# A change to a kernel

A Trainium2 kernel in raw Bass. Each change is traced through the code before it is run; then its result is given, and at the end why.

## The inputs

From the reference program:

~~~python
kernel_name = 'mk_flamingo_gated_d1_seqx_r4_2958f5'
~~~

The reference program's inputs, by name, type and shape:

~~~text
x: float32 [16, 256, 256]
ctx_1024: float32 [16, 256, 256]
g_xattn: float32 [1]
g_ffn: float32 [1]
L0_xattn_igate_w: float32 [8, 768]
L0_xattn_igate_b: float32 [8]
L0_xattn_fgate_w: float32 [8, 768]
L0_xattn_fgate_b: float32 [8]
L0_xattn_ln_scale: float32 [256]
L0_ffn_gate_w: float32 [256, 8]
L0_ffn_ew1: float32 [8, 256, 512]
L0_ffn_ew2: float32 [8, 256, 512]
L0_ffn_ew3: float32 [8, 512, 256]
L0_ffn_sw1: float32 [256, 512]
L0_ffn_sw2: float32 [256, 512]
L0_ffn_sw3: float32 [512, 256]
~~~

## The kernel

This version passes the check below. Parts that the changes do not touch are left out, as marked.

~~~python
from contextlib import ExitStack
import concourse.bass as bass
from concourse import mybir
F32 = mybir.dt.float32
F16 = mybir.dt.float16
BF16 = mybir.dt.bfloat16
I32 = mybir.dt.int32
U32 = mybir.dt.uint32
ALU = mybir.AluOpType
ACT = mybir.ActivationFunctionType
AX = mybir.AxisListType
P = 128
LN_EPS = 1e-5
DEN_EPS = 1e-6
MASKED = -1e30
W_SCALE = 64.0
def at(n, count=1):
    return bass.ds(n, count)
def wait_from(eng, sem, value):
    if isinstance(value, int) and value <= 0:
        return
    eng.wait_ge(sem, value)
class Steps:
    def __init__(self, eng, sem, base=0):
        self.eng, self.sem, self.base, self.n = eng, sem, base, 0
    def then(self, instruction):
        instruction.then_inc(self.sem, 1)
        self.n += 1
        self.eng.wait_ge(self.sem, self.base + self.n)
def stepped(eng, unroll, total, step):
    for u in range(unroll):
        step(u, u, 0)
    with eng.Fori(1, total // unroll) as i:
        for u in range(unroll):
            step(unroll * i + u, u, i)
def looped(eng, unroll, first, end, step):
    with eng.Fori(0, (end - first) // unroll) as i:
        for u in range(unroll):
            step(unroll * i + (first + u), (first + u) % unroll, i + (first + u) // unroll)
def within(b, lag, batches):
    return not isinstance(b, int) or 0 <= b - lag < batches
def flamingo_block(nc, x, ctx_in, g_xattn, g_ffn, igate_w, igate_b, fgate_w, fgate_b, ln_scale,
                   gate_w, ew1, ew2, ew3, sw1, sw2, sw3, out):
    B, S, D = x.shape
    NH = igate_w.shape[0]
    DH = D // NH
    VW = DH + 2
    E = gate_w.shape[1]
    HID = ew1.shape[2]
    TPB = S // P
    TT = B * TPB
    C = D // P
    HPC = NH // C
    BH = B * NH
    DONE = TPB * (B - 3)
    assert BH == P and DH == 32 and HID == 4 * P and TPB == 2
    QK_SCALE = DH ** -0.5
    KH = HID // P
    PIECE = C * HID
    PIECES = 3 * (E + 1)
    TOP = 2
    NT = (TOP * TT * P + E * (P - 1)) // P
    PADS = E + NT - TOP * TT
    ROW = 2 * D + 32
    es = ExitStack()
    with es:
        def sb(name, shape, dt, stack=es):
            return stack.enter_context(nc.sbuf_tensor(name, shape, dt))
        def sem(name):
            return es.enter_context(nc.semaphore(name))
        x_v = x.rearrange("b (t p) d -> p (b t) d", p=P)
        c_v = ctx_in.rearrange("b (t p) d -> p (b t) d", p=P)
        out_v = out[0:TT * P, :].rearrange("(t p) d -> p t d", p=P)
        qk = nc.dram_tensor("qk_split", [B, 2, 2, NH, DH, S], F16, kind="Internal").ap()
        slots = nc.dram_tensor("slots", [(NT + PADS) * P, ROW // 2], U32, kind="Internal").ap()
        am = nc.dram_tensor("gate_parts", [3, 2, BH, S], BF16, kind="Internal").ap()
        ident = sb("ident", [P, P], F32)
        ident_h = sb("ident_h", [P, P], F16)
        earlier = sb("earlier", [P, P], BF16)
        ones_b = sb("ones_b", [P, P], BF16)
        pad_row = sb("pad_row", [P, ROW // 2], U32)
        xs = sb("xs", [P, TT, D], F32)
        stage = sb("stage", [P, 2, PIECE], F32)
        half = sb("half", [P, TT], F32)
        small = sb("small", [P, 7, TT], F32)
        mean = sb("mean", [P, TT], F32)
        rstd = sb("rstd", [P, TT], F32)
        stats = sb("stats", [P, TT, 6], F32)
        gains = sb("gains", [P, 2], F32)
        gains_in = sb("gains_in", [P, 2], F32)
        ps = es.enter_context(nc.psum_tensor("ps", [P, 8, 512], F32))
        early = ExitStack()
        with early:
            ln_gain = sb("ln_gain", [P, D], F32, early)
            ident_b = sb("ident_b", [P, P], BF16, early)
            causal = sb("causal", [P, P], BF16, early)
            v_ext = sb("v_ext", [P, 2, TT, NH, VW], F16, early)
            gw_rows = sb("gw_rows", [2 * NH, 3 * D], F32, early)
            gw_sum = sb("gw_sum", [P, 2, C, 2 * NH], F32, early)
            gw = sb("gw", [P, 2, 2, C, 2 * NH], F16, early)
            gw_tmp = sb("gw_tmp", [P, C, 2 * NH], F32, early)
            split = sb("split", [P, 4, 2, 2, C, S], F16, early)
            g_tok = sb("g_tok", [P, TPB, 2, BH], F32, early)
            bias = sb("bias", [P, 2, NH], F32, early)
            ones = sb("ones", [P, S], F32, early)
            zf = sb("zf", [P, S], F32, early)
            zt = sb("zt", [P, S], F32, early)
            lf = sb("lf", [P, S], F32, early)
            cs = sb("cs", [P, S], F32, early)
            am32 = sb("am32", [P, 2, S], F32, early)
            am_r = sb("am_r", [P, 2, S], F32, early)
            am_p = sb("am_p", [P, 3, 2, S], BF16, early)
            nd = sb("nd", [P, S], F32, early)
            en_h = sb("en_h", [P, S], F32, early)
            en = sb("en", [P, TPB, BH], F32, early)
            ks = sb("ks", [3 * DH, 2, NH, S], F16, early)
            qs = sb("qs", [3 * DH, 2, NH, S], F16, early)
            a_rows = sb("a_rows", [6, 2, NH, S], BF16, early)
            m_rows = sb("m_rows", [6, 2, NH, S], BF16, early)
            loading = ExitStack()
            with loading:
                c_raw = sb("c_raw", [P, 8, TPB, D], F32, loading)
                qn = sb("qn", [P, 2, TPB, D], F32, loading)
            decay = sb("decay", [P, 2, 2, 3 * P], F32, early)
            cmat = sb("cmat", [P, 2, 2, 3 * P], F32, early)
            c16 = sb("c16", [P, NH // 2, 2, 2, 3 * P], F16, early)
            den = sb("den", [P, 2, 2, TPB, NH // 2], F32, early)
            h_bn = sb("h_bn", [P, 2, TPB, 6], F32, early)
            h_mv = sb("h_mv", [P, 2, TPB, 2], F32, early)
            h_scale = sb("h_scale", [P, 2, TPB], F32, early)
            eps = sb("eps", [P, TPB], F32, early)
            hbuf = sb("hbuf", [P, TT, D], F32, early)
        w16 = sb("w16", [P, PIECES, 2, PIECE], F16)
        xr_w = sb("xr", [P, TT, ROW // 2], U32)
        xr = xr_w[:].bitcast(F16)
        xt = sb("xt", [P, 2, 2 * D], F16)
        slot_i = sb("slot_i", [P, TOP, TT], U32)
        tile_e = sb("tile_e", [P, NT], I32)
        pad_slot = sb("pad_slot", [P, PADS], U32)
        normal_rows = ExitStack()
        with normal_rows:
            xn = sb("xn", [P, 4, D], F32, normal_rows)
        act_g = sb("act_g", [P, HID], F32)
        hid = sb("hid", [P, HID], F32)
        hid_t = sb("hid_t", [P, 2, HID], F16)
        y = sb("y", [P, 2, D], F32)
        row_t = [xt[:, 0], xt[:, 1], hid_t[:, 0], hid_t[:, 1]]
        routing = ExitStack()
        with routing:
            rg = sb("rg", [P, C, E], F32, routing)
            rg16 = sb("rg16", [P, 2, C, E], F16, routing)
            lg = sb("lg", [P, TT, E], F32, routing)
            hot = sb("hot", [P, TOP, TT, E], F32, routing)
            hot_b = sb("hot_b", [P, TT, E], BF16, routing)
            pos = sb("pos", [P, TT, E], F32, routing)
            cum = sb("cum", [P, TT, E], F32, routing)
            top = sb("top", [P, 8, TT], F32, routing)
            slot_f = sb("slot_f", [P, TOP, TT], F32, routing)
            per_e = sb("per_e", [P, 4, E], F32, routing)
            past = sb("past", [P, NT, E], F32, routing)
            tile_f = sb("tile_f", [P, NT], F32, routing)
            count_i = sb("count_i", [P, NT], I32, routing)
            count_f = sb("count_f", [P, NT], F32, routing)
            rev = sb("rev", [P, E], F32, routing)
            thresh = sb("thresh", [P, TT], F32, routing)
            ones_t = sb("ones_t", [P, TT], F32, routing)
            own_f = sb("own_f", [P, 1], F32, routing)
            spare_f = sb("spare_f", [P, PADS], F32, routing)
            pad_f = sb("pad_f", [P, 2, PADS], F32, routing)
            pad_end = sb("pad_end", [P, PADS], F32, routing)
            tmp = past[:, 0:TT]
            fill = lg[:].rearrange("p t e -> p (t e)").rearrange("p (e t) -> p e t", e=E)
        rows_w = sb("rows", [P, 4, ROW // 2], U32)
        rows = rows_w[:].bitcast(F16)
        meta = xr_w[:, :, D:ROW // 2].bitcast(F32)
        gates_ps = ps[:, 4, :].rearrange("p (t g n) -> p t g n", t=TPB, g=2)
        x_in = [sem(f"x_in{u}") for u in range(4)]
        c_in = [sem(f"c_in{u}") for u in range(8)]
        gw_in, vec_in = sem("gw_in"), sem("vec_in")
        consts, pool_step, half_set = sem("consts"), sem("pool_step"), sem("half_set")
        gw_tr, gw_ready = sem("gw_tr"), sem("gw_ready")
        var_ready, rstd_ready = sem("var_ready"), sem("rstd_ready")
        qn_ready, q_tr, k_tr, hi_ready, lo_ready = (sem(n) for n in ("qn_ready", "q_tr", "k_tr", "hi_ready", "lo_ready"))
        split_out = [sem(f"split_out{u}") for u in range(4)]
        gates_done, v_ready = sem("gates_done"), sem("v_ready")
        g_copied, g_tr, exp_ready, ln_ready, nabs_ready = (
            sem(n) for n in ("g_copied", "g_tr", "exp_ready", "ln_ready", "nabs_ready"))
        nd_ready, en_ready, en_tr, en_tok = (sem(n) for n in ("nd_ready", "en_ready", "en_tr", "en_tok"))
        am_ready, am_out = sem("am_ready"), sem("am_out")
        dve_step, x_stats_done, division, residual_added = (
            sem(n) for n in ("dve_step", "x_stats_done", "division", "residual_added"))
        heads_in = [sem(f"heads_in{u}") for u in range(2)]
        arg_ready, s_ready, decay_ready, c_ready, c_hi, c_lo, h_ready, h_read = (
            sem(n) for n in ("arg_ready", "s_ready", "decay_ready", "c_ready", "c_hi", "c_lo", "h_ready", "h_read"))
        gain_set, v_hi = sem("gain_set"), sem("v_hi")
        h_stats, h_mv_ready, h_var, h_rstd, h_gained, x1_stats = (
            sem(n) for n in ("h_stats", "h_mv_ready", "h_var", "h_rstd", "h_gained", "x1_stats"))
        tanh_ready = sem("tanh_ready")
        pad_set, pad_out = sem("pad_set"), sem("pad_out")
        rg_in, rg_ready, numbers = sem("rg_in"), sem("rg_ready"), sem("numbers")
        xn_ready, xhi_ready, xlo_ready, row_tr, row_copied, logits_done = (
            sem(n) for n in ("xn_ready", "xhi_ready", "xlo_ready", "row_tr", "row_copied", "logits_done"))
        lg_read, gap_ready, gap_exp, hot_ready, ranks_done = (
            sem(n) for n in ("lg_read", "gap_ready", "gap_exp", "hot_ready", "ranks_done"))
        routed, meta_set, scattered = sem("routed"), sem("meta_set"), sem("scattered")
        stage_in = [sem(f"stage_in{u}") for u in range(2)]
        rows_in = [sem(f"rows_in{u}") for u in range(4)]
        piece_hi, piece_lo = sem("piece_hi"), sem("piece_lo")
        x_tr, xt_ready, up1, up2, silu, hid_ready, hid_tr, hid_hi, hid_lo, down_done = (
            sem(n) for n in ("x_tr", "xt_ready", "up1", "up2", "silu", "hid_ready", "hid_tr", "hid_hi", "hid_lo",
                             "down_done"))
        y_ready, y_out = sem("y_ready"), [sem(f"y_out{u}") for u in range(2)]
        ye_ready, add_turn, added = sem("ye_ready"), sem("add_turn"), sem("added")
        block = es.enter_context(nc.Block())
        @block.sync
        def _(sp):
            def load_x(b, u, i):
                wait_from(sp, x_in[u], 16 * i)
                sp.dma_start(xs[:, at(TPB * b, TPB)], x_v[:, at(TPB * b, TPB)]).then_inc(x_in[u], 16)
            def load_ctx(b, u, i):
                wait_from(sp, k_tr, b - 7)
                wait_from(sp, v_ready, b - 7)
                sp.dma_start(c_raw[:, u], c_v[:, at(TPB * b, TPB)]).then_inc(c_in[u], 16)
            stepped(sp, 4, B, load_x)
            stepped(sp, 8, B, load_ctx)
            for u in range(4):
                sp.wait_ge(split_out[u], 16 * (B // 4))
            def load_qk(b, u):
                for dst, which, parts in ((qs, 0, (0, 1, 0)), (ks, 1, (0, 0, 1))):
                    for r, part in enumerate(parts):
                        sp.dma_start(dst[DH * r:DH * (r + 1), u],
                                     qk[at(b), which, part].rearrange("o h d s -> d (o h) s")).then_inc(heads_in[u], 16)
            def load_gates(b, u):
                sp.dma_start(m_rows[0:3, u], am[:, 0, at(NH * b, NH), :]).then_inc(heads_in[u], 16)
                sp.dma_start(a_rows[3:6, u], am[:, 1, at(NH * b, NH), :]).then_inc(heads_in[u], 16)
            def load_heads(b, u, i):
                sp.wait_ge(s_ready, NH * (b - 1))
                load_qk(b, u)
                load_gates(b, u)
            for b in range(2):
                load_qk(b, b)
            sp.wait_ge(am_ready, 1)
            sp.dma_start(am.rearrange("a k n s -> n a k s"), am_p[:]).then_inc(am_out, 16)
            sp.wait_ge(am_out, 16)
            for b in range(2):
                load_gates(b, b)
            looped(sp, 2, 2, B, load_heads)
            def load_piece(src, slot):
                sp.dma_start(stage[:, slot], src).then_inc(stage_in[slot], 16)
            def expert_piece(e, m):
                w, chunks = ((ew1, C), (ew2, C), (ew3, KH))[m]
                return w[at(e)].rearrange("e (c p) n -> p (e c) n", c=chunks)
            shared_pieces = [w.rearrange("(c p) n -> p c n", p=P) for w in (sw1, sw2, sw3)]
            for k in range(2):
                load_piece(shared_pieces[k], k)
            sp.wait_ge(h_ready, NH // 2 * B)
            sp.wait_ge(residual_added, B)
            for c in range(C):
                sp.dma_start(rg[:, c], gate_w[P * c:P * (c + 1), :]).then_inc(rg_in, 16)
            sp.wait_ge(piece_lo, 1)
            load_piece(shared_pieces[2], 0)
            for k in (3, 4):
                sp.wait_ge(piece_lo, k - 1)
                load_piece(expert_piece(0, k - 3), k % 2)
            def store_shared(n, p):
                sp.wait_ge(y_ready, n + 1)
                sp.dma_start(out_v[:, at(n)], y[:, p:p + 1]).then_inc(y_out[p], 16)
            def shared_turn(n, u, e, m):
                store_shared(n - 1, (u - 1) % 2)
                sp.wait_ge(piece_lo, n + 3)
                load_piece(expert_piece(e, m), u % 2)
            with sp.Fori(0, 3) as i:
                for u in range(6):
                    shared_turn(6 * i + (u + 1), u + 1, 2 * i + (u + 2) // 3, (u + 2) % 3)
            for n in range(19, PIECES - 4):
                shared_turn(n, n, (n + 1) // 3, (n + 1) % 3)
            for n in range(PIECES - 4, TT - 1):
                store_shared(n - 1, (n - 1) % 2)
            sp.wait_ge(scattered, 16 * (TOP * TT + PADS))
            def load_rows(k, u, i):
                wait_from(sp, added, 16 * (k - 3))
                sp.dma_start(rows_w[:, u], slots[at(P * k, P), :]).then_inc(rows_in[u], 16)
            for k in range(4):
                load_rows(k, k, 0)
            for n in (TT - 2, TT - 1):
                store_shared(n, n % 2)
            looped(sp, 4, 4, NT - 3, load_rows)
            for k in range(NT - 3, NT):
                load_rows(k, k % 4, k // 4)
            sp.wait_ge(added, 16 * NT)
        @block.gpsimd
        def _(pool):
            order = Steps(pool, pool_step)
            order.then(nc.gpsimd.memset(ident[:], 0.0))
            order.then(nc.gpsimd.affine_select(out=ident[:], in_=ident[:], compare_op=ALU.not_equal, fill=1.0,
                                               base=0, pattern=[[-1, P]], channel_multiplier=1))
            nc.gpsimd.tensor_copy(ident_h[:], ident[:])
            order.then(nc.gpsimd.memset(causal[:], 0.0))
            order.then(nc.gpsimd.affine_select(out=causal[:], in_=causal[:], compare_op=ALU.is_ge, fill=MASKED,
                                               base=0, pattern=[[1, P]], channel_multiplier=-1))
            nc.gpsimd.memset(ones[:], 1.0)
            nc.gpsimd.tensor_copy(ident_b[:], ident[:]).then_inc(consts, 1)
            order.then(nc.gpsimd.memset(earlier[:], 1.0))
            order.then(nc.gpsimd.affine_select(out=earlier[:], in_=earlier[:], compare_op=ALU.is_ge, fill=0.0,
                                               base=-1, pattern=[[1, P]], channel_multiplier=-1))
            nc.gpsimd.memset(ones_b[:], 1.0)
            order.then(nc.gpsimd.memset(pad_row[:], 0))
            nc.gpsimd.iota(pad_row[:, D + E:D + E + 1].bitcast(I32), pattern=[[0, 1]], base=TT * P,
                           channel_multiplier=1).then_inc(pad_set, 1)
            nc.gpsimd.memset(eps[:], LN_EPS)
            nc.gpsimd.memset(half[:], -0.5).then_inc(half_set, 1)
            pool.wait_ge(half_set, 1)
            nc.gpsimd.memset(a_rows[:], 1.0)
            nc.gpsimd.memset(m_rows[:], 1.0)
            nc.gpsimd.memset(v_ext[:, 0, :, :, DH:VW], 1.0)
            nc.gpsimd.memset(v_ext[:, 1, :, :, DH:VW], 0.0).then_inc(consts, 1)
            def reciprocal_root(n, tiles):
                pool.wait_ge(var_ready, n)
                nc.gpsimd.tensor_tensor(rstd[:, tiles], small[:, 6, tiles], half[:, tiles], ALU.pow).then_inc(rstd_ready, 1)
            reciprocal_root(1, slice(0, TT // 2))
            reciprocal_root(2, slice(TT // 2, TT))
            def values(b, u, i):
                v = c_raw[:, u].rearrange("p t (h d) -> p t h d", h=NH)
                v_high, v_low = (v_ext[:, k, at(TPB * b, TPB), :, 0:DH] for k in range(2))
                pool.wait_ge(v_hi, b + 1)
                nc.gpsimd.tensor_tensor(v_low, v, v_high, ALU.subtract).then_inc(v_ready, 1)
            stepped(pool, 8, B, values)
            pool.wait_ge(pad_set, 1)
            pool.dma_start(out[TT * P:TT * P + P, :], pad_row[:, 0:D].bitcast(F32)).then_inc(pad_out, 16)
            def mixed_low(b, u, i):
                for pair in range(NH // 2):
                    if within(b, 0, B):
                        pool.wait_ge(c_hi, NH // 2 * b + pair + 1)
                        nc.gpsimd.tensor_tensor(c16[:, pair, 1], cmat[:, pair % 2], c16[:, pair, 0],
                                                ALU.subtract).then_inc(c_lo, 1)
                    if pair == 1 and within(b, 2, B):
                        head_scale(b - 2, u)
            def head_scale(b, slot):
                pool.wait_ge(h_mv_ready, b + 1)
                nc.gpsimd.tensor_tensor(h_scale[:, slot], h_mv[:, slot, :, 1], eps[:], ALU.add).then_inc(h_var, 1)
                pool.wait_ge(h_var, b + 1)
                nc.gpsimd.tensor_tensor(h_scale[:, slot], h_scale[:, slot], half[:, 0:TPB], ALU.pow).then_inc(h_rstd, 1)
            for b in range(2):
                mixed_low(b, b, 0)
            looped(pool, 2, 2, B, mixed_low)
            mixed_low(B, 0, 0)
            reciprocal_root(3, slice(0, DONE))
            mixed_low(B + 1, 1, 0)
            pool.wait_ge(h_ready, NH // 2 * B)
            pool.wait_ge(residual_added, B)
            reciprocal_root(4, slice(DONE, TT))
            def number(dst, columns, pattern, base):
                order.then(nc.gpsimd.iota(count_i[:, 0:columns], pattern=pattern, base=base, channel_multiplier=0))
                order.then(nc.gpsimd.tensor_copy(dst, count_i[:, 0:columns]))
            number(rev[:], E, [[-1, E]], E)
            number(thresh[:], TT, [[P, TT]], 0)
            number(count_f[:], NT, [[1, NT]], 0)
            order.then(nc.gpsimd.iota(count_i[:, 0:1], pattern=[[0, 1]], base=0, channel_multiplier=1))
            order.then(nc.gpsimd.tensor_copy(own_f[:], count_i[:, 0:1]))
            order.then(nc.gpsimd.iota(count_i[:, 0:PADS], pattern=[[P, PADS]], base=NT * P, channel_multiplier=1))
            order.then(nc.gpsimd.tensor_copy(spare_f[:], count_i[:, 0:PADS]))
            nc.gpsimd.memset(pad_end[:], float(NT * P))
            nc.gpsimd.memset(ones_t[:], 1.0).then_inc(numbers, 1)
            order.then(nc.gpsimd.memset(meta, 0.0))
            nc.gpsimd.iota(xr_w[:, :, D + E:D + E + 1].bitcast(I32), pattern=[[P, TT], [0, 1]], base=0,
                           channel_multiplier=1).then_inc(meta_set, 1)
            pool.wait_ge(routed, 1)
            pool.wait_ge(meta_set, 2)
            pool.wait_ge(pad_out, 16)
            for k in range(TOP):
                for t in range(TT):
                    nc.gpsimd.indirect_dma_start(
                        out=slots, out_offset=bass.IndirectOffsetOnAxis(ap=slot_i[:, k, t:t + 1], axis=0),
                        in_=xr_w[:, t, :], in_offset=None).then_inc(scattered, 16)
            pool.wait_ge(routed, 3)
            for c in range(PADS):
                nc.gpsimd.indirect_dma_start(
                    out=slots, out_offset=bass.IndirectOffsetOnAxis(ap=pad_slot[:, c:c + 1], axis=0),
                    in_=pad_row[:], in_offset=None).then_inc(scattered, 16)
            for p in range(2):
                pool.wait_ge(y_out[p], 16 * TT // 2)
            def add_rows(k, u, i):
                pool.wait_ge(ye_ready, k + 1)
                wait_from(pool, added, 16 * k)
                pool.sem_inc(add_turn, 1)
                nc.gpsimd.indirect_dma_start(
                    out=out, out_offset=bass.IndirectOffsetOnAxis(
                        ap=rows_w[:, u, D + E:D + E + 1], axis=0),
                    in_=y[:, u % 2], in_offset=None, compute_op=ALU.add).then_inc(added, 16)
            for k in range(4):
                add_rows(k, k, 0)
            looped(pool, 4, 4, NT - 3, add_rows)
            for k in range(NT - 3, NT):
                add_rows(k, k % 4, k // 4)
        @block.scalar
        def _(act):
            act.dma_start(gw_rows[0:NH, :], igate_w).then_inc(gw_in, 16)
            act.dma_start(gw_rows[NH:2 * NH, :], fgate_w).then_inc(gw_in, 16)
            act.dma_start(gains_in[:, 0:1], g_xattn.unsqueeze(0).partition_broadcast(P)).then_inc(vec_in, 16)
            act.dma_start(gains_in[:, 1:2], g_ffn.unsqueeze(0).partition_broadcast(P)).then_inc(vec_in, 16)
            act.dma_start(ln_gain[:], ln_scale.unsqueeze(0).partition_broadcast(P)).then_inc(vec_in, 16)
            act.dma_start(bias[:, 0, :], igate_b.unsqueeze(0).partition_broadcast(P)).then_inc(vec_in, 16)
            act.dma_start(bias[:, 1, :], fgate_b.unsqueeze(0).partition_broadcast(P)).then_inc(vec_in, 16)
            act.wait_ge(vec_in, 16 * 5)
            nc.scalar.activation(gains[:], gains_in[:], ACT.Tanh).then_inc(tanh_ready, 1)
            def store_split(b, u):
                act.wait_ge(lo_ready, 2 * b + 2)
                act.dma_start(qk[at(b)].rearrange("o w l (c g) d s -> (g d) (o w l) c s", c=C),
                              split[:, u].rearrange("p w l c s -> p (w l) c s")).then_inc(split_out[u], 16)
            def high(b, u, i):
                p = u % 2
                wait_from(act, split_out[u % 4], 16 * (2 * i + u // 4))
                wait_from(act, gates_done, b - 3)
                act.wait_ge(q_tr, b + 1)
                nc.scalar.activation(split[:, u % 4, 0, 0], ps[:, p], ACT.Copy).then_inc(hi_ready, 1)
                act.wait_ge(k_tr, b + 1)
                nc.scalar.activation(split[:, u % 4, 1, 0], ps[:, 2 + p], ACT.Copy).then_inc(hi_ready, 1)
                act.wait_ge(c_in[u], 16 * i + 16)
                nc.scalar.activation(v_ext[:, 0, at(TPB * b, TPB), :, 0:DH],
                                     c_raw[:, u].rearrange("p t (h d) -> p t h d", h=NH), ACT.Copy).then_inc(v_hi, 1)
                if not isinstance(b, int) or b > 0:
                    store_split(b - 1, (u - 1) % 4)
            stepped(act, 8, B, high)
            store_split(B - 1, 3)
            act.wait_ge(nabs_ready, 1)
            nc.scalar.activation(zt[:], zt[:], ACT.Exp).then_inc(exp_ready, 1)
            act.wait_ge(exp_ready, 1)
            nc.scalar.activation(zt[:], zt[:], ACT.Ln, bias=1.0).then_inc(ln_ready, 1)
            act.wait_ge(nd_ready, 1)
            nc.scalar.activation(en_h[:], nd[:], ACT.Exp, scale=-1.0).then_inc(en_ready, 1)
            def decays(n, q):
                act.wait_ge(arg_ready, n + 1)
                wait_from(act, c_ready, 2 * (n - 1))
                nc.scalar.activation(decay[:, q], ps[:, 2 * q:2 * q + 2, 0:3 * P], ACT.Exp).then_inc(decay_ready, 1)
            def mixed_high(n, pair):
                act.wait_ge(c_ready, 2 * n + 2)
                wait_from(act, h_ready, n - 3)
                nc.scalar.activation(c16[:, pair, 0], cmat[:, pair % 2], ACT.Copy).then_inc(c_hi, 1)
            def decays_and_high(b, u, i):
                for pair in range(NH // 2):
                    n = NH // 2 * b + pair
                    decays(n, pair % 2)
                    if within(b, 0 if pair else 1, B):
                        mixed_high(n - 1, (pair - 1) % (NH // 2))
            for b in range(2):
                decays_and_high(b, b, 0)
            looped(act, 2, 2, B, decays_and_high)
            mixed_high(NH // 2 * B - 1, NH // 2 - 1)
            def piece_high(k, slot, turn):
                act.wait_ge(stage_in[slot], 16 * turn + 16)
                nc.scalar.activation(w16[:, at(k), 0].rearrange("p o n -> p (o n)"), stage[:, slot], ACT.Copy,
                                     scale=W_SCALE).then_inc(piece_hi, 1)
            def copy_rows(n, u):
                act.wait_ge(row_tr, n + 1)
                wait_from(act, logits_done, n - 3)
                nc.scalar.activation(row_t[u % 4], ps[:, u % 4, 0:D].bitcast(F16), ACT.Copy).then_inc(row_copied, 1)
            def row_high(n, u, i):
                act.wait_ge(xn_ready, n + 1)
                nc.scalar.activation(xr[:, at(n), 0:D].rearrange("p o d -> p (o d)"), xn[:, u % 4],
                                     ACT.Copy).then_inc(xhi_ready, 1)
                if not isinstance(n, int) or n > 2:
                    copy_rows(n - 3, (u - 3) % 4)
                if isinstance(n, int) and n == 7:
                    piece_high(2, 0, 1)
            act.wait_ge(residual_added, B)
            for k in range(2):
                piece_high(k, k, 0)
            stepped(act, 8, TT, row_high)
            for n in range(TT - 3, TT):
                copy_rows(n, n % 4)
            act.wait_ge(logits_done, TT)
            def copy_x(n, p):
                act.wait_ge(x_tr, n + 1)
                wait_from(act, up2, n - 1)
                nc.scalar.activation(xt[:, p], ps[:, 7, 0:D].bitcast(F16), ACT.Copy).then_inc(xt_ready, 1)
            def gate_silu(n, p):
                act.wait_ge(up1, n + 1)
                wait_from(act, hid_ready, n)
                nc.scalar.activation(act_g[:], ps[:, p], ACT.Silu, scale=1.0 / W_SCALE).then_inc(silu, 1)
            def hid_high(n, p):
                act.wait_ge(hid_tr, n + 1)
                wait_from(act, down_done, n)
                nc.scalar.activation(hid_t[:, 0], ps[:, 4], ACT.Copy).then_inc(hid_hi, 1)
            def expert_y(k, u, i):
                e = act.value_load(tile_e[0:1, at(k)], min_val=0, max_val=E - 1)
                act.wait_ge(down_done, TT + k + 1)
                act.wait_ge(rows_in[u], 16 * i + 16)
                if isinstance(k, int) and k < 2:
                    act.wait_ge(y_out[k], 16 * (TT // 2))
                wait_from(act, added, 16 * (k - 1))
                nc.scalar.activation(y[:, u % 2], ps[:, 5, 0:D], ACT.Copy,
                                     scale=rows_w[:, u, D:D + E].bitcast(F32)[:, at(e)]).then_inc(ye_ready, 1)
            def shared_step(n, p, half, with_piece=True):
                gate_silu(n, p)
                copy_x(n + 1, 1 - p)
                hid_high(n, p)
                if with_piece:
                    piece_high(n + 2, p, half + 1)
            copy_x(0, 0)
            gate_silu(0, 0)
            copy_x(1, 1)
            act.wait_ge(gap_ready, 1)
            nc.scalar.activation(top[:, 4], top[:, 3], ACT.Exp, scale=1.0 / W_SCALE).then_inc(gap_exp, 1)
            hid_high(0, 0)
            shared_step(1, 1, 0)
            shared_step(2, 0, 1)
            looped(act, 2, 3, PIECES - 2, shared_step)
            looped(act, 2, PIECES - 2, TT - 1, lambda n, p, half: shared_step(n, p, half, False))
            shared_step(TT - 1, 1, 0, False)
            def expert_step(k, u, i, last=False):
                gate_silu(TT + k, u % 2)
                if not last:
                    copy_x(TT + k + 1, 1 - u % 2)
                if not isinstance(k, int) or k > 0:
                    expert_y(k - 1, (u - 1) % 4, i if u else i - 1)
                hid_high(TT + k, u % 2)
# ... lines 517 to 523 left out
        def _(dve):
            order = Steps(dve, dve_step)
            def layer_stats(tiles):
                me, mo, ve, vo = (stats[:, tiles, k] for k in (1, 4, 2, 5))
                s = small[:, :, tiles]
                nc.vector.tensor_tensor(s[:, 0], me, mo, ALU.add)
                nc.vector.tensor_tensor(s[:, 1], me, mo, ALU.subtract)
                order.then(nc.vector.tensor_tensor(s[:, 2], ve, vo, ALU.add))
                nc.vector.tensor_scalar(mean[:, tiles], s[:, 0], 0.5, None, ALU.mult)
                order.then(nc.vector.scalar_tensor_tensor(s[:, 3], s[:, 1], 0.25, s[:, 1], ALU.mult, ALU.mult))
                order.then(nc.vector.scalar_tensor_tensor(s[:, 4], s[:, 2], 1.0 / D, s[:, 3], ALU.mult, ALU.add))
                nc.vector.tensor_scalar(s[:, 6], s[:, 4], LN_EPS, None, ALU.add).then_inc(var_ready, 1)
            def gate_weights():
                dve.wait_ge(gw_tr, 1)
                wt = ps[:, 5, 0:6 * 2 * NH].rearrange("p (k n) -> p k n", k=6)
                nc.vector.tensor_scalar(gw_sum[:, 0], wt[:, 0:2], W_SCALE, None, ALU.mult)
                order.then(nc.vector.tensor_scalar(gw_tmp[:], wt[:, 2:4], W_SCALE, None, ALU.mult))
                order.then(nc.vector.scalar_tensor_tensor(gw_sum[:, 1], wt[:, 4:6], W_SCALE, gw_tmp[:], ALU.mult,
                                                          ALU.add))
                order.then(nc.vector.tensor_copy(gw[:, :, 0], gw_sum[:]))
                nc.vector.tensor_tensor(gw[:, :, 1], gw_sum[:], gw[:, :, 0], ALU.subtract).then_inc(gw_ready, 1)
            def x_stats(b, u, i):
                dve.wait_ge(x_in[u], 16 * i + 16)
                for t in range(TPB):
                    last = nc.vector.bn_stats(stats[:, at(TPB * b + t)], xs[:, at(TPB * b + t)])
                last.then_inc(x_stats_done, 1)
# ... lines 550 to 555 left out
            def queries(b, u, i):
                p = u % 2
                wait_from(dve, q_tr, b - 1)
                for t in range(TPB):
                    n = TPB * b + t
                    last = nc.vector.tensor_scalar(qn[:, p, t], xs[:, at(n)].rearrange("p o d -> p (o d)"),
                                                   mean[:, at(n)], rstd[:, at(n)], ALU.subtract, ALU.mult)
                last.then_inc(qn_ready, 1)
            def low(b, u, i):
                p = u % 2
                for w in range(2):
                    dve.wait_ge(hi_ready, 2 * b + w + 1)
                    nc.vector.tensor_tensor(split[:, u, w, 1].rearrange("p c s -> p (c s)"), ps[:, 2 * w + p],
                                            split[:, u, w, 0].rearrange("p c s -> p (c s)"),
                                            ALU.subtract).then_inc(lo_ready, 1)
            def queries_and_low(b, u, i):
                queries(b + 1, u + 1, i)
                low(b, u, i)
# ... lines 574 to 615 left out
            def mix(n, q, j):
                if j == 0:
                    dve.wait_ge(decay_ready, n + 1)
                    wait_from(dve, c_lo, n - 1)
                dve.wait_ge(s_ready, 2 * n + j + 1)
                nc.vector.scalar_tensor_tensor(cmat[:, q, j], ps[:, 4 + j, 0:3 * P], QK_SCALE, decay[:, q, j],
                                               ALU.mult, ALU.mult).then_inc(c_ready, 1)
            def divide(b, side, part):
                m = 2 * b + side
                h_ps = ps[:, 6 + side, 0:TPB * (NH // 2) * (DH + 1)].rearrange("p (t h e) -> p t h e", t=TPB, h=NH // 2)
                if part == 0:
                    dve.wait_ge(h_ready, 2 * (m + 1))
                    nc.vector.tensor_copy(den[:, side, 0], h_ps[:, :, :, DH]).then_inc(division, 1)
                elif part == 1:
                    dve.wait_ge(division, 4 * m + 1)
# ... lines 631 to 637 left out
                else:
# ... lines 639 to 641 left out
                    h_sb = hbuf[:, at(TPB * b, TPB)].rearrange("p t (h d) -> p t h d", h=NH)
                    nc.vector.tensor_tensor(h_sb[:, :, NH // 2 * side:NH // 2 * (side + 1)], h_ps[:, :, :, 0:DH],
                                            den[:, side, 1].unsqueeze(3).broadcast_to([P, TPB, NH // 2, DH]),
                                            ALU.mult).then_inc(h_read, 1)
            def head_stats(b, slot):
                for t in range(TPB):
                    last = nc.vector.bn_stats(h_bn[:, slot, t], hbuf[:, at(TPB * b + t)].rearrange("p o d -> p (o d)"))
                last.then_inc(h_stats, 1)
            def head_mean_var(b, slot):
                for t in range(TPB):
                    last = nc.vector.bn_aggr(h_mv[:, slot, t], h_bn[:, slot, t])
                last.then_inc(h_mv_ready, 1)
            def gain(b, slot):
                dve.wait_ge(h_mv_ready, b + 1)
                for t in range(TPB):
                    h_n = hbuf[:, at(TPB * b + t)].rearrange("p o d -> p (o d)")
                    nc.vector.scalar_tensor_tensor(h_n, h_n, h_mv[:, slot, t, 0:1], ln_gain[:], ALU.subtract,
                                                   ALU.mult).then_inc(h_gained, 1)
            def residual(b, slot, t):
                dve.wait_ge(h_gained, TPB * b + t + 1)
                if t == 0:
                    dve.wait_ge(h_rstd, b + 1)
                h_n, x_n = (a[:, at(TPB * b + t)].rearrange("p o d -> p (o d)") for a in (hbuf, xs))
                done = nc.vector.scalar_tensor_tensor(x_n, h_n, h_scale[:, slot, t:t + 1], x_n, ALU.mult, ALU.add)
                if t == TPB - 1:
                    done.then_inc(residual_added, 1)
            def residual_stats(b, t):
                done = nc.vector.bn_stats(stats[:, at(TPB * b + t)], xs[:, at(TPB * b + t)])
                if t == TPB - 1:
                    done.then_inc(x1_stats, 1)
# ... lines 672 to 706 left out
            def piece_low(k, slot):
                dve.wait_ge(piece_hi, k + 1)
                nc.vector.scalar_tensor_tensor(
                    w16[:, at(k), 1].rearrange("p o n -> p (o n)"), stage[:, slot], W_SCALE,
                    w16[:, at(k), 0].rearrange("p o n -> p (o n)"), ALU.mult, ALU.subtract).then_inc(piece_lo, 1)
# ... lines 712 to 714 left out
            def row_low(n, u):
                dve.wait_ge(xhi_ready, n + 1)
                nc.vector.tensor_tensor(xr[:, at(n), D:2 * D].rearrange("p o d -> p (o d)"), xn[:, u % 4],
                                        xr[:, at(n), 0:D].rearrange("p o d -> p (o d)"), ALU.subtract).then_inc(xlo_ready, 1)
# ... lines 719 to 743 left out
            def pick(k, values, best):
                order.then(nc.vector.tensor_reduce(top[:, best], values[:], AX.X, ALU.max))
                order.then(nc.vector.tensor_tensor(tmp[:], values[:], by_tile(top[:, best]), ALU.is_equal))
                order.then(nc.vector.tensor_tensor(tmp[:], tmp[:], by_expert(rev[:]), ALU.mult))
                order.then(nc.vector.tensor_reduce(top[:, 2], tmp[:], AX.X, ALU.max))
                order.then(nc.vector.tensor_tensor(hot[:, k], tmp[:], by_tile(top[:, 2]), ALU.is_equal))
# ... lines 750 to 754 left out
            def softmax_weights():
                dve.wait_ge(gap_exp, 1)
                order.then(nc.vector.tensor_scalar(top[:, 5], top[:, 4], 1.0, None, ALU.add))
                order.then(nc.vector.reciprocal(top[:, 6], top[:, 5]))
                order.then(nc.vector.tensor_scalar(top[:, 6], top[:, 6], gains[:, 1:2], None, ALU.mult))
                order.then(nc.vector.tensor_tensor(top[:, 7], top[:, 4], top[:, 6], ALU.mult))
            def expert_weights():
                order.then(nc.vector.tensor_tensor(tmp[:], hot[:, 0], by_tile(top[:, 6]), ALU.mult))
                order.then(nc.vector.tensor_tensor(pos[:], hot[:, 1], by_tile(top[:, 7]), ALU.mult))
                dve.wait_ge(meta_set, 1)
                nc.vector.tensor_tensor(meta[:, :, 0:E], tmp[:], pos[:], ALU.add).then_inc(meta_set, 1)
            def routing_ranks():
                dve.wait_ge(ranks_done, 1)
                before = ps[:, 6, 0:TT * E].rearrange("p (t e) -> p t e", e=E)
                totals = ps[:, 6, TT * E:2 * TT * E].rearrange("p (t e) -> p t e", e=E)
                for e in range(E):
                    last = nc.vector.tensor_tensor_scan(cum[:, :, e], ones_t[:], totals[:, :, e], 0.0, ALU.mult, ALU.add)
                order.then(last)
                order.then(nc.vector.tensor_tensor(pos[:], cum[:], totals, ALU.subtract))
                order.then(nc.vector.tensor_tensor(pos[:], pos[:], before, ALU.add))
            def expert_starts():
                order.then(nc.vector.tensor_tensor(fill[:], cum[:, TT - 1, :].unsqueeze(2).broadcast_to([P, E, TT]),
                                                   thresh[:].unsqueeze(1).broadcast_to([P, E, TT]), ALU.is_gt))
                order.then(nc.vector.tensor_reduce(per_e[:, 0], fill[:], AX.X, ALU.add))
                order.then(nc.vector.tensor_tensor_scan(per_e[:, 1], ones_t[:, 0:E], per_e[:, 0], 0.0, ALU.mult, ALU.add))
                order.then(nc.vector.tensor_tensor(per_e[:, 2], per_e[:, 1], per_e[:, 0], ALU.subtract))
                order.then(nc.vector.tensor_scalar(per_e[:, 3], per_e[:, 2], float(P), None, ALU.mult))
                order.then(nc.vector.tensor_tensor(pos[:], pos[:], by_expert(per_e[:, 3]), ALU.add))
            def pick_slot(k):
                order.then(nc.vector.tensor_tensor(tmp[:], pos[:], hot[:, k], ALU.mult))
                order.then(nc.vector.tensor_reduce(slot_f[:, k], tmp[:], AX.X, ALU.add))
            def both_slots():
                pick_slot(0)
                pick_slot(1)
                nc.vector.tensor_copy(slot_i[:], slot_f[:]).then_inc(routed, 1)
            def routing_tiles():
                order.then(nc.vector.tensor_tensor(past[:], count_f[:].unsqueeze(2).broadcast_to([P, NT, E]),
                                                   per_e[:, 1].unsqueeze(1).broadcast_to([P, NT, E]), ALU.is_ge))
                order.then(nc.vector.tensor_reduce(tile_f[:], past[:], AX.X, ALU.add))
                order.then(nc.vector.tensor_scalar(tile_f[:], tile_f[:], float(E - 1), None, ALU.min))
                nc.vector.tensor_copy(tile_e[:], tile_f[:]).then_inc(routed, 1)
            def routing_pads():
                order.then(nc.vector.tensor_scalar(pad_end[:, 0:E], per_e[:, 1], float(P), None, ALU.mult))
                nc.vector.tensor_tensor(pad_f[:, 0, 0:E], per_e[:, 3], cum[:, TT - 1], ALU.add)
                order.then(nc.vector.tensor_scalar(pad_f[:, 0, E:PADS], thresh[:, 0:PADS - E], pad_end[:, E - 1:E],
                                                   None, ALU.add))
                order.then(nc.vector.tensor_scalar(pad_f[:, 0], pad_f[:, 0], own_f[:, 0:1], None, ALU.add))
                order.then(nc.vector.tensor_tensor(pad_f[:, 1], pad_f[:, 0], pad_end[:], ALU.is_lt))
                order.then(nc.vector.tensor_tensor(pad_f[:, 0], pad_f[:, 0], spare_f[:], ALU.subtract))
                order.then(nc.vector.tensor_tensor(pad_f[:, 0], pad_f[:, 0], pad_f[:, 1], ALU.mult))
                order.then(nc.vector.tensor_tensor(pad_f[:, 0], pad_f[:, 0], spare_f[:], ALU.add))
                nc.vector.tensor_copy(pad_slot[:], pad_f[:, 0]).then_inc(routed, 1)
            def hid_product(n, p):
                dve.wait_ge(silu, n + 1)
                dve.wait_ge(up2, n + 1)
                wait_from(dve, hid_tr, n)
                nc.vector.tensor_tensor(hid[:], act_g[:], ps[:, 2 + p], ALU.mult).then_inc(hid_ready, 1)
            def hid_low(n, p):
                dve.wait_ge(hid_hi, n + 1)
                nc.vector.tensor_tensor(hid_t[:, 1], ps[:, 4], hid_t[:, 0], ALU.subtract).then_inc(hid_lo, 1)
            def shared_y(n, p, half):
                dve.wait_ge(down_done, n + 1)
                wait_from(dve, y_out[p], 16 * half)
                nc.vector.scalar_tensor_tensor(y[:, p], ps[:, 5, 0:D], gains[:, 1:2],
                                               xs[:, at(n)].rearrange("p o d -> p (o d)"),
                                               ALU.mult, ALU.add).then_inc(y_ready, 1)
            def shared_step(n, p, half, with_piece=True, between=None):
                hid_product(n, p)
                if not isinstance(n, int) or n > 0:
                    shared_y(n - 1, 1 - p, half if p else half - 1)
                if between:
                    between()
                hid_low(n, p)
                if with_piece:
                    piece_low(n + 2, p)
# ... lines 830 to 842 left out
            def expert_step(k, u, i):
                hid_product(TT + k, u % 2)
                if isinstance(k, int) and k == 0:
                    shared_y(TT - 1, 1, (TT - 1) // 2)
                hid_low(TT + k, u % 2)
# ... lines 848 to 853 left out
        def _(pe):
# ... lines 855 to 861 left out
            def gate_products(b, u):
                pe.wait_ge(lo_ready, 2 * b + 2)
                for t in range(TPB):
                    terms = [(w, l, c, g) for w in range(2) for c in range(C) for l, g in ((0, 0), (0, 1), (1, 0))]
                    for k, (w, l, c, g) in enumerate(terms):
                        last = nc.tensor.matmul(gates_ps[:, t, :, at(NH * b, NH)], split[:, u, w, l, c, P * t:P * (t + 1)],
                                                gw[:, w, g, c, :].rearrange("p (g h) -> p g h", g=2),
                                                start=k == 0, stop=k == len(terms) - 1)
                last.then_inc(gates_done, 1)
# ... lines 871 to 901 left out
            def exponents(b, u, turn, pair):
# ... lines 903 to 906 left out
                for j in range(2):
                    h = 2 * pair + j
                    bank = ps[:, 2 * q + j]
                    nc.tensor.matmul(bank[:, 0:S], a_rows[:, u, h, 0:P], m_rows[:, u, h, :], start=True, stop=False,
                                     skip_group_check=True)
                    nc.tensor.matmul(bank[:, S:S + P], a_rows[:, u, h, P:S], m_rows[:, u, h, P:S], start=False,
                                     stop=False, skip_group_check=True)
                    for k in (0, 2):
# ... lines 915 to 917 left out
            def scores(b, u, pair):
                n = NH // 2 * b + pair
                for j in range(2):
                    h = 2 * pair + j
                    wait_from(pe, c_ready, 2 * n - 1 + j)
                    nc.tensor.matmul(ps[:, 4 + j, 0:S], ks[:, u, h, 0:P], qs[:, u, h, :], start=True, stop=True)
                    nc.tensor.matmul(ps[:, 4 + j, S:S + P], ks[:, u, h, P:S], qs[:, u, h, P:S], start=True,
                                     stop=True).then_inc(s_ready, 1)
            def heads(b, pair):
                n, side = NH // 2 * b + pair, pair // 2
                pe.wait_ge(c_lo, n + 1)
                if pair % 2 == 0:
                    wait_from(pe, h_read, 2 * b + side - 1)
                bank = ps[:, 6 + side, 0:TPB * (NH // 2) * (DH + 1)].rearrange("p (t h e) -> p t h e", t=TPB, h=NH // 2)
                for j in range(2):
                    h = 2 * pair + j
                    for t, blocks in ((0, ((0, 0),)), (1, ((1, 0), (2, 1)))):
                        terms = [(block, kt, a, g) for block, kt in blocks for a, g in ((0, 0), (0, 1), (1, 0))]
                        for k, (block, kt, a, g) in enumerate(terms):
                            last = nc.tensor.matmul(
                                bank[:, t, h % (NH // 2), :], c16[:, pair, a, j, P * block:P * (block + 1)],
                                v_ext[:, g, at(TPB * b + kt), h, 0:DH + 1].rearrange("p o e -> p (o e)"),
                                start=k == 0, stop=k == len(terms) - 1)
                last.then_inc(h_ready, 1)
            def attend(b, u, i, first=False, last=False):
                for pair in range(NH // 2):
                    ahead = (b, u, i, pair + 1) if pair < NH // 2 - 1 else None if last else (b + 1, 1 - u, i + u, 0)
                    if ahead:
                        exponents(*ahead)
                    if pair >= 2 or not first:
                        heads(b if pair >= 2 else b - 1, (pair - 2) % (NH // 2))
                    if ahead:
                        scores(ahead[0], ahead[1], ahead[3])
# ... lines 951 to 961 left out
            SPLIT = ((0, 0), (0, 1), (1, 0))
            def transpose_rows(bank, src):
                view = ps[:, bank, 0:D].bitcast(F16)
                for k in range(2 * C):
                    last = nc.tensor.transpose(view[:, P * k:P * (k + 1)], src[:, P * k:P * (k + 1)], ident_h[:])
                return last
            def logits(n, u):
                pe.wait_ge(row_copied, n + 1)
                terms = [(c, a, g) for c in range(C) for a, g in SPLIT]
                for k, (c, a, g) in enumerate(terms):
                    last = nc.tensor.matmul(ps[:, 6, at(E * n, E)], row_t[u][:, D * a + P * c:D * a + P * (c + 1)],
                                            rg16[:, g, c, :], start=k == 0, stop=k == len(terms) - 1)
                last.then_inc(logits_done, 1)
            def row_turn(n, u, i):
                pe.wait_ge(xlo_ready, n + 1)
                wait_from(pe, row_copied, n - 3)
                transpose_rows(u % 4, xr[:, at(n), 0:2 * D].rearrange("p o d -> p (o d)")).then_inc(row_tr, 1)
                if isinstance(n, int) and n == 2:
                    pe.wait_ge(rg_ready, 1)
                if not isinstance(n, int) or n > 1:
                    logits(n - 2, (u - 2) % 4)
# ... lines 983 to 985 left out
            def ranks():
                pe.wait_ge(hot_ready, 1)
                pe.wait_ge(lg_read, 1)
                nc.tensor.matmul(ps[:, 6, 0:TT * E], earlier[:], hot_b[:].rearrange("p t e -> p (t e)"), start=True,
                                 stop=True)
                nc.tensor.matmul(ps[:, 6, TT * E:2 * TT * E], ones_b[:], hot_b[:].rearrange("p t e -> p (t e)"), start=True,
                                 stop=True).then_inc(ranks_done, 1)
            def turn_x(n, src):
                wait_from(pe, xt_ready, n)
                transpose_rows(7, src).then_inc(x_tr, 1)
            def turn_own(n):
                turn_x(n, xr[:, at(n), 0:2 * D].rearrange("p o d -> p (o d)"))
            def turn_slots(k, u, i):
                pe.wait_ge(rows_in[u], 16 * i + 16)
                turn_x(TT + k, rows[:, u, 0:2 * D])
            def up(n, p, piece):
                pe.wait_ge(xt_ready, n + 1)
                wait_from(pe, hid_ready, n - 1)
                for m, done in ((0, up1), (1, up2)):
                    terms = [(c, a, g) for c in range(C) for a, g in SPLIT]
                    for k, (c, a, g) in enumerate(terms):
                        w = w16[:, at(piece + m), g, HID * c:HID * (c + 1)].rearrange("p o n -> p (o n)")
                        last = nc.tensor.matmul(ps[:, 2 * m + p], xt[:, p, D * a + P * c:D * a + P * (c + 1)], w,
                                                start=k == 0, stop=k == len(terms) - 1)
                    last.then_inc(done, 1)
            def down(n, p, piece):
                pe.wait_ge(hid_lo, n + 1)
                terms = [(c, a, g) for c in range(KH) for a, g in SPLIT]
                for k, (c, a, g) in enumerate(terms):
                    w = w16[:, at(piece + 2), g, D * c:D * (c + 1)].rearrange("p o n -> p (o n)")
                    last = nc.tensor.matmul(ps[:, 5, 0:D], hid_t[:, a, P * c:P * (c + 1)], w,
                                            start=k == 0, stop=k == len(terms) - 1)
                last.then_inc(down_done, 1)
            def turn_hid(n, p):
                pe.wait_ge(hid_ready, n + 1)
                wait_from(pe, hid_lo, n)
                for c in range(KH):
                    last = nc.tensor.transpose(ps[:, 4, P * c:P * (c + 1)], hid[:, P * c:P * (c + 1)], ident[:])
                last.then_inc(hid_tr, 1)
            def shared_step(n, p, half):
                up(n, p, 0)
                if not isinstance(n, int) or n < TT - 1:
                    turn_own(n + 1)
                else:
                    turn_slots(0, 0, 0)
                if not isinstance(n, int) or n > 0:
                    wait_from(pe, y_ready, n - 1)
                    down(n - 1, 1 - p, 0)
                turn_hid(n, p)
# ... lines 1035 to 1045 left out
            def load_expert(k, u):
                pe.reg_load(expert_of[u], tile_e[0:1, at(k)])
            def pieces_of(u):
                return 3 + 3 * pe.snap(expert_of[u], min_val=0, max_val=E - 1)
# ... lines 1050 to 1077 left out
_INS = ['x', 'ctx_1024', 'g_xattn', 'g_ffn', 'L0_xattn_igate_w', 'L0_xattn_igate_b', 'L0_xattn_fgate_w',
        'L0_xattn_fgate_b', 'L0_xattn_ln_scale', 'L0_ffn_gate_w', 'L0_ffn_ew1', 'L0_ffn_ew2', 'L0_ffn_ew3',
        'L0_ffn_sw1', 'L0_ffn_sw2', 'L0_ffn_sw3']
def kernel(**inputs):
# ... lines 1082 to 1087 left out
    for name in _INS:
        a = _np.ascontiguousarray(inputs[name])
        arrays[f"in_{name}_dram"] = a
        args.append(nc.dram_tensor(f"in_{name}_dram", a.shape, _mybir.dt.from_np(a.dtype), kind="ExternalInput").ap())
    b, s, d = inputs['x'].shape
    args.append(nc.dram_tensor("out_0_dram", (b * s + P, d), _mybir.dt.float32, kind="ExternalOutput").ap())
# ... lines 1094 to 1097 left out
~~~

## The check

Each version is built for the chip and then run in the instruction-level simulator with its race detector on. The run must end, and the outputs must be finite and agree with the reference within bounds. A version can fail by a data race, a semaphore race, a deadlock, NaN or inf, wrong values, a read of memory that it has not written, or a refusal by the build. The simulator fills memory that was never written with NaN and refuses most reads of bytes that still belong to an earlier tile. The race detector takes semaphore waits and drains, with what follows from them, as order. Queue order serves between TensorE's matmuls and transposes, except in the row-tile case below; on another engine it does not order a compute instruction's write after an earlier compute instruction's read, whatever the distance. It also counts as data races, when nothing orders them, two engines on one PSUM bank and 32-partition quadrant, reads included; two matmuls from different row tiles of one tiling mode into one bank and quadrant; and two Pool instructions in which different Q7 cores both read or both write the same 16 partitions, the cores being counted from each operand's start partition. A wait on an engine's compute instruction covers its earlier compute instructions. Most reads of SBUF or PSUM bytes last written under another tensor's name are refused, padding included.

## Change 1, to the kernel above

~~~diff
--- before.py
+++ after.py
@@ -14,6 +14,7 @@
 DEN_EPS = 1e-6
 MASKED = -1e30
 W_SCALE = 64.0
+BF16_ONES = 0x3F803F80
 def at(n, count=1):
     return bass.ds(n, count)
 def wait_from(eng, sem, value):
@@ -113,10 +114,10 @@
             nd = sb("nd", [P, S], F32, early)
             en_h = sb("en_h", [P, S], F32, early)
             en = sb("en", [P, TPB, BH], F32, early)
-            ks = sb("ks", [3 * DH, 2, NH, S], F16, early)
-            qs = sb("qs", [3 * DH, 2, NH, S], F16, early)
-            a_rows = sb("a_rows", [6, 2, NH, S], BF16, early)
-            m_rows = sb("m_rows", [6, 2, NH, S], BF16, early)
+            ks = sb("ks", [P, 2, NH, S], F16, early)
+            qs = sb("qs", [P, 2, NH, S], F16, early)
+            a_rows = sb("a_rows", [P, 2, NH, S], BF16, early)
+            m_rows = sb("m_rows", [P, 2, NH, S], BF16, early)
             loading = ExitStack()
             with loading:
                 c_raw = sb("c_raw", [P, 8, TPB, D], F32, loading)
@@ -310,8 +311,12 @@
             nc.gpsimd.memset(eps[:], LN_EPS)
             nc.gpsimd.memset(half[:], -0.5).then_inc(half_set, 1)
             pool.wait_ge(half_set, 1)
-            nc.gpsimd.memset(a_rows[:], 1.0)
-            nc.gpsimd.memset(m_rows[:], 1.0)
+            order.then(nc.gpsimd.memset(a_rows[:].bitcast(U32), 0))
+            order.then(nc.gpsimd.memset(a_rows[0:6].bitcast(U32), BF16_ONES))
+            order.then(nc.gpsimd.memset(m_rows[:].bitcast(U32), 0))
+            order.then(nc.gpsimd.memset(m_rows[0:6].bitcast(U32), BF16_ONES))
+            order.then(nc.gpsimd.memset(ks[3 * DH:P].bitcast(U32), 0))
+            order.then(nc.gpsimd.memset(qs[3 * DH:P].bitcast(U32), 0))
             nc.gpsimd.memset(v_ext[:, 0, :, :, DH:VW], 1.0)
             nc.gpsimd.memset(v_ext[:, 1, :, :, DH:VW], 0.0).then_inc(consts, 1)
             def reciprocal_root(n, tiles):
~~~

### Trace

1. The diff, in order.
 - Hunk 1 adds the integer constant `BF16_ONES = 0x3F803F80`.
 - Hunk 2 widens `ks` and `qs` from 96 to 128 partitions, and `a_rows` and `m_rows` from 6 to 128. Free shapes and dtypes stay.
 - Hunk 3 replaces two Pool memsets with six, each through `order.then` on `pool_step`: all of `a_rows` to 0, `a_rows[0:6]` to the pattern, the same pair for `m_rows`, then `ks[3 * DH:P]` and `qs[3 * DH:P]` to 0.

2. Shapes. `BH == P` gives 128, and C = D/128. The loop bounds fit B=16, NH=8, D=256, S=256, so C=2. Each of the four buffers holds 2·8·256·2 = 8192 bytes per partition. Partition count does not alter bytes per partition, since the allocation already reserved them on all 128. So every offset stays as it was, and the space sum has no growth.

3. Is the bit pattern right? One bf16 1.0 is 0x3F80, and a U32 word holding 0x3F80 in both halves gives two ones whichever half comes first. If the memset value passes through fp32 on the way, does it survive? The highest set bit is 29 and the lowest is 7, a span of 23 bits, so fp32 holds it exactly. The zero words are zero in bf16 and fp16 alike.

4. Is the bitcast legal? The innermost dim is S=256 two-byte elements, so 128 words, and each row starts on a multiple of 4. Slices start at partition 0 or 96, with 128, 6 or 32 partitions, inside the tensors. The operands are SBUF ones on Pool, and `pad_row` already takes an integer memset in U32.

5. New writes against each other. `a_rows[:]` to 0 and then `a_rows[0:6]` is a write after write on Pool. The first goes through `Steps.then`: `instruction.then_inc(self.sem, 1)` followed by `self.eng.wait_ge(self.sem, self.base + self.n)`. Counting from the top, the earlier `order.then` calls are ident 2, causal 2, earlier 2, pad_row 1, which makes 7. The new ones wait for 8 through 13. Only `order` raises `pool_step` in the printed Pool code, and later calls in `number` go on from 14. Each value is met by exactly one increment, so neither the counts nor the waits conflict.

6. Q7 cores. With start partition 96, `ks[96:128]` is written by cores 0 and 1 as counted from the operand's start, where a full-width memset has cores 6 and 7 there. Can it race with a neighbour? Before it stands `m_rows[0:6]`, waited on at 11. The full `m_rows` write is waited on at 10, and everything before the block is covered by `pool.wait_ge(half_set, 1)`. `ks` is waited on at 12, `qs` at 13, and only then comes the `v_ext` memset. Both sides are ordered by waits, not by Pool program order, which the Trainium skill's GPSIMD engine reference says does not hold between cores.

7. Who now reads the added partitions? `scores` reads `ks[:, u, h, 0:P]` and `qs[:, u, h, :]`, now K=128. Rows 0 to 95 come from `load_qk`, `dst[DH * r:DH * (r + 1), u]` with r = 0, 1, 2, and 96 to 127 from the memsets, for both u. `exponents` reads `a_rows[:, u, h, 0:P]` with `m_rows[:, u, h, :]`. Rows 6 to 127 are 0 on both sides, and `a_rows[0:3]` and `m_rows[3:6]` keep ones. `load_gates` puts data into `m_rows[0:3]` and `a_rows[3:6]`. The extra products are 0·0, so no NaN enters and the sums are unchanged. No later load touches partitions 96 to 127 of `ks`, so trip b=2, a middle trip and b=15 find the same zeros.

8. Is PE ordered after the new memsets? Its opening lines are left out. The old `a_rows` and `m_rows` memsets had no increment of their own, yet PE read their ones in `exponents`. The passing check therefore needed a wait leading back to a later Pool increment, the first such being the `v_ext` memset's `consts`. All six new memsets complete before that `v_ext` memset is issued, so any such wait covers them too. `scores` follows the first `exponents` in PE order, per `attend`; the prologue itself is unseen, but its K and Q depend on DMAs that follow `hi_ready` and `lo_ready`, downstream of `rstd_ready`, a Pool increment issued after the memsets.

9. DMA against memset. `load_gates` writes rows that the memsets also write. SP waits for `split_out` first, whose data come through `queries` and the `rstd` that Pool writes in `reciprocal_root`, later in the Pool stream than the memsets. `load_qk` in rows 0 to 95 does not overlap the memsets at all.

10. Reuse of the bytes. Before `ks` the early tensors sum to roughly 72 KiB, and the four buffers end near 104 KiB. `w16`, with E=8, has 27·2·1024·2 = 110592 bytes from the same start, so they lie under its pieces 17 and up. `piece_high` starts after `act.wait_ge(residual_added, B)`. The last residual follows the last `h_ready`, an increment by PE after every `scores` and `exponents`. This orders the wider reads, partitions 96 to 127 included, before the overwrite, and the memsets long before.

11. Row tiles. The K=6 and K=96 matmuls become K=128 from partition 0. Both still write fp32 into `ps` within one bank: 384 columns in all, 1536 bytes. The `start=True` and `start=False` flags are untouched. The remaining terms in `exponents` are partly left out, but fuller row coverage brings no different row tile into the bank beyond the full array.

12. Hang? Pool's new waits are on its own finished memsets, with nothing from another engine. DVE's `var_ready` and ACT's work do not gate them. Consumers merely start later.

13. Weighing. No fault was found. The riskiest new access is PE's read of `ks` and `qs` partitions 96 to 127. It is closed by `order.then(nc.gpsimd.memset(qs[3 * DH:P].bitcast(U32), 0))` standing before the `consts` increment. The remaining doubt rests on unseen lines and on the integer memset value. The forecast is a pass.

Verdict before the run: it passes the check (chance of passing: 93 in 100).

### Result

The version passed the check. It also gave the right result on a Trainium2 chip.

## Why change 1 passed

A near version failed with a data race:

~~~text
RaceCondition: Serialization hazard (Pool instruction with Q7 core 0 writing SBUF partitions 96-111 then Pool instruction with Q7 core 6 writing SBUF partitions 96-111): the earlier instruction is Pool instruction #25 and engine Pool is only synchronized with Pool instructions through #22 when the current instruction issues; two Q7 cores both reading, or both writing, the same 16 SBUF partitions at the same time can corrupt data and hang the Pool engine (seen on trn2 hardware). Make the Pool engine wait for the earlier instruction's completion before it issues the current one.
Earlier instruction:
[cut]
~~~

From that version to this one:

~~~diff
--- before.py
+++ after.py
@@ -313,9 +313,9 @@
             pool.wait_ge(half_set, 1)
             order.then(nc.gpsimd.memset(a_rows[:].bitcast(U32), 0))
-            nc.gpsimd.memset(a_rows[0:6].bitcast(U32), BF16_ONES)
+            order.then(nc.gpsimd.memset(a_rows[0:6].bitcast(U32), BF16_ONES))
             order.then(nc.gpsimd.memset(m_rows[:].bitcast(U32), 0))
-            nc.gpsimd.memset(m_rows[0:6].bitcast(U32), BF16_ONES)
-            nc.gpsimd.memset(ks[3 * DH:P].bitcast(U32), 0)
-            nc.gpsimd.memset(qs[3 * DH:P].bitcast(U32), 0)
+            order.then(nc.gpsimd.memset(m_rows[0:6].bitcast(U32), BF16_ONES))
+            order.then(nc.gpsimd.memset(ks[3 * DH:P].bitcast(U32), 0))
+            order.then(nc.gpsimd.memset(qs[3 * DH:P].bitcast(U32), 0))
             nc.gpsimd.memset(v_ext[:, 0, :, :, DH:VW], 1.0)
             nc.gpsimd.memset(v_ext[:, 1, :, :, DH:VW], 0.0).then_inc(consts, 1)
~~~

The rule comes from the check and the message: two different Q7 cores, counted from each operand's start partition, may not both read or both write the same 16 partitions unless a wait or an explicit drain on Pool orders the later instruction after the earlier.

The added memsets of `ks[3 * DH:P]` and `qs[3 * DH:P]` start at partition 96, so core 0 writes 96-111 and core 1 writes 112-127. The next instruction, `nc.gpsimd.memset(v_ext[:, 0, :, :, DH:VW], 1.0)`, starts at partition 0, so cores 6 and 7 write those partitions. The bytes differ, but the partitions are the same.

What keeps this right is `order.then(nc.gpsimd.memset(qs[3 * DH:P].bitcast(U32), 0))`: `Steps.then` increments `pool_step` and waits for 13 before the `v_ext` memset issues. The `ks` memset is waited on at 12.

The near version left both bare. Its message has core 0, then core 6, on 96-111, with instruction #25 unfinished and Pool synchronized only through #22. This fits the wait on the full `m_rows` memset, followed by `m_rows[0:6]`, `ks` and `qs` as three unwaited ones. The pair is then likely `qs` and the first `v_ext` memset, since the instruction text is cut.

On data, rows 96 to 127 of `ks` and `qs` and rows 6 to 127 of `a_rows` and `m_rows` are zero, so the wider contraction adds nothing.

The trace in hindsight. Step 6 decided it: it counted the cores from partition 96, named cores 6 and 7 of a full-width memset as the conflict, and closed it with the waits at 12 and 13. The recount of `pool_step`, 7 earlier calls and then 8 through 13, agrees.

Step 10 is false in "pieces 17 and up". With its own sizes, 73920 bytes of early tensors precede `ks` and a piece takes 4096, so the buffers begin in piece 18. The ordering through `residual_added` is unaffected.

Step 8 rests on PE's left-out opening, and step 11 on the left-out part of `exponents`. The pass settles both for the simulator, and also the integer memset value. The correct result on the chip supports that value there.

To carry over. When a Pool memset starting at a nonzero partition is added, count the Q7 cores for it and for its Pool neighbours, each from its own operand's start partition. Where different cores write the same 16 partitions, look for a wait between them, even if the tensors differ.
